# A change to a kernel

A Trainium2 kernel in raw Bass. Each change is traced through the code before it is run; then its result is given, and at the end why.

## The inputs

From the reference program:

~~~python
kernel_name = 'mk_metaformer_d1_conv_nchw128_r2_2fcd9e'
~~~

The reference program's inputs, by name, type and shape:

~~~text
x: float32 [4, 64, 32, 32]
L0_conv_offset_w: float32 [18, 64, 3, 3]
L0_conv_offset_b: float32 [18]
L0_conv_mask_w: float32 [9, 64, 3, 3]
L0_conv_mask_b: float32 [9]
L0_conv_weight: float32 [64, 64, 3, 3]
L0_conv_bn_gamma: float32 [64]
L0_conv_bn_beta: float32 [64]
L0_conv_bn_mean: float32 [64]
L0_conv_bn_var: float32 [64]
L0_ffn_sigma: float32 [16]
L0_ffn_phi: float32 [2048, 16]
L0_ffn_M_u: float32 [4, 3, 64, 64]
L0_ffn_M_phi_plus: float32 [4, 16, 64, 64]
L0_ffn_M_phi_minus: float32 [4, 16, 64, 64]
L0_ffn_log_weights: float32 [4]
L0_ffn_gumbel: float32 [4]
~~~

## The kernel

This version passes the check below. Parts that the changes do not touch are left out, as marked.

~~~python
import numpy as np
import concourse.bass as bass
from concourse import mybir
from contextlib import ExitStack
F32, F16, I32 = mybir.dt.float32, mybir.dt.float16, mybir.dt.int32
ALU, ACT, AX = mybir.AluOpType, mybir.ActivationFunctionType, mybir.AxisListType
P = 128
B, C, H, W = 4, 64, 32, 32
T = H * W
BP = B // 2
NJ = T // (2 * P)
NQ = BP * NJ
NR = 2 * NQ
BLK = 4
TAPS = 9
NOFF = 3 * TAPS
NCH = 32
ROW = 4 * C
SIDE = H + 1
PH, PW = H + 2, W + 2
K = 16
HALF = T // 2
BRANCHES = 4
HLEN = HALF + 2
HPAD = P + 2
HROW = HPAD + HALF + 2
START = 2
LN1_EPS, LN2_EPS, BN_EPS = 1e-6, 1e-5, 1e-5
U_SCALE = 32.0
PHI_SCALE = 256.0
SEGS = [(0, HALF // 8), (HALF // 8, HALF // 4), (HALF // 4, HALF // 2), (HALF // 2, HALF)]
RSQRT_SEED = float(0x5F3759DF)
TAP_HALVES = (range(0, 5), range(5, 9))
NCOL = P + 1
WARM_UP = 9
HOSTED_AT = ((3, 4, 5, 10), (11, 12, 13, 15))
def metaformer_kernel(nc, x, offset_w, offset_b, mask_w, mask_b, weight, gamma, beta, mean, var,
                      sigma, phi, m_u, m_plus, m_minus, log_weights, gumbel, ident_in, grid_in, first_row_in, out):
    ctx = ExitStack()
    with ctx:
        def sb(name, shape, dt=F32):
            return ctx.enter_context(nc.sbuf_tensor(name, shape, dt))
        def sem(name):
            return ctx.enter_context(nc.semaphore(name))
        def dram(name, shape, dt=F32):
            return nc.dram_tensor(name, shape, dt, kind="Internal").ap()
        def ap(a, offset, dims):
            return bass.AP(a.tensor, offset, dims)
        padded = dram("padded", [B, PH, PW, C])
        table = [dram(f"corner_table{i}", [2 * SIDE * SIDE, ROW]) for i in range(BP)]
        hankel = dram("filter_rows", [K, 4, HROW], F16)
        ident_swap = sb("ident_swap", [P, 3, P])
        ident, swap = ident_swap[:, 0, :], ident_swap[:, 1, :]
        fold = ident_swap[:, 2, 0:C]
        grid = sb("grid", [P, 8, NOFF])
# ... lines 56 to 63 left out
        bn_row = sb("bn_row", [P, 4, C])
        x_tok = sb("x_tok", [P, NQ, 2, 2, C])
        stat = sb("stat", [P, 6, 16])
        offs = sb("offs", [P, NQ, BLK, NOFF])
        mask = sb("mask", [P, NQ, BLK, TAPS])
        pos = sb("pos", [P, BLK, TAPS, 2])
        pos_i = sb("pos_i", [P, BLK, TAPS, 2], I32)
        corner = sb("corner", [P, BLK, TAPS, 2])
        frac = sb("frac", [P, BLK, TAPS, 2])
        anti = sb("anti", [P, BLK, TAPS, 2])
        my = sb("my", [P, 2, BLK, TAPS])
        idx_f = sb("idx_f", [P, BLK, TAPS])
        idx = sb("idx", [P, 2, BLK, TAPS], I32)
        wts = sb("wts", [P, 2, BLK, TAPS, 4])
        G = sb("G", [P, BLK, TAPS, ROW])
        V = sb("V", [P, 2, TAPS * C])
        vT = sb("vT", [P, 2, 5, P])
        y_chan = sb("y_chan", [P, P])
        expo = sb("expo", [P, 2, C])
        sil = sb("sil", [P, 2, C])
        cen = sb("cen", [P, 2, C])
        sq = sb("sq", [P, 2, C])
        st2 = sb("st2", [P, 6, 2])
        u_tok = sb("u_tok", [P, 2 * C])
        u_hi = sb("u_hi", [P, NQ, 2, 2, C], F16)
        u_lo = sb("u_lo", [P, NQ, 2, 2, C], F16)
        f_max = sb("f_max", [K, 4])
        f_diag = sb("f_diag", [K, K])
        sig = sb("sig", [P, 4, K])
        f_scale = sb("f_scale", [P, K])
        br = sb("br", [P, 10, BRANCHES])
        w_diag = sb("w_diag", [P, BRANCHES, 3, P])
        mu_raw = sb("mu_raw", [C, BRANCHES, 3 * C])
        mu = sb("mu", [P, 4, 3, C])
        u_conv = sb("u_conv", [P, 2, 2, 2, P])
        o_sb = sb("o_sb", [P, 2, 2 * P])
        filt = sb("filt", [P, K * 2 * HLEN])
        filt_h = filt[:].bitcast(F16).rearrange("s (k p h c) -> s k p h c", k=K, p=2, h=2)
        mixw = sb("mixw", [P, 4, 2, K * C])
        mixw_flat = mixw[:].rearrange("c s p k -> c (s p k)")
        late = 8 * 2 * HLEN
        m_raw = filt[:, late:late + 4096].rearrange("d (r m k e) -> d r m (k e)", r=BRANCHES, m=2, k=8)
        n_pad_flat = filt[:, late + 4096:late + 4096 + BP * PH * PW]
        n_pad = n_pad_flat.rearrange("c (b y x) -> c b y x", b=BP, y=PH)
        off_ch = filt[:, late + 6408:late + 7432].rearrange("n (b s) -> n b s", b=2)
        w_raw = filt[0:C, late + 7432:late + 8008]
        x_ch = mixw_flat[:, 0:BP * T].rearrange("c (b t) -> c b t", b=BP)
        x_rev = mixw_flat[:, BP * T:2 * BP * T].rearrange("c (b t) -> c b t", b=BP)
        w_off_dup = mixw_flat[0:NOFF, 4096:5248].rearrange("o (t h c) -> o t h c", t=TAPS, h=2)
        w_off_raw = mixw_flat[0:NOFF, 5248:5824]
        f_rows = mixw_flat[0:K, 5824:5824 + 2 * HROW].bitcast(F16).rearrange("k (p h c) -> k p h c", p=2, h=2)
        phi_sb = mixw_flat[:, 7112:7240].rearrange("s (j p k) -> s j p k", j=NJ, p=2)
        n_uT = sb("n_uT", [P, 2 * BP * (1 + HALF)])
        n_tok = n_uT[:, 0:NQ * 4 * C].rearrange("s (q b p c) -> s q b p c", q=NQ, b=2, p=2)
        uT = n_uT[:].rearrange("c (p b a) -> c p b a", p=2, b=BP)
        bank = [ctx.enter_context(nc.psum_tensor(f"bank{i}", [P, 512], F32)) for i in range(8)]
        conv_ps, acc_ps = bank[0:2], bank[2:4]
        val_ps, tail_ps, off_ps = bank[4:6], bank[6], bank[7]
        tok_ps = off_ps
        y_ps, y_chan_ps = tail_ps[:, 256:256 + 2 * C], tail_ps[:, 384:384 + P]
        s_x = [sem(f"s_x{i}") for i in range(BP)]
        s_ident, s_const, s_woff, s_w, s_bn, s_phi, s_mats, s_small = (
            sem(n) for n in ("s_ident", "s_const", "s_woff", "s_w", "s_bn", "s_phi", "s_mats", "s_small"))
        ones_ready = sem("ones_ready")
        zeroed, border_stored, padded_stored = sem("zeroed"), sem("border_stored"), [sem(f"padded_stored{i}") for i in range(BP)]
        table_stored = [sem(f"table_stored{i}") for i in range(BP)]
        x_reversed = sem("x_reversed")
        x_turned, x_copied, n_ready, n_turned, n_copied = (
            sem(n) for n in ("x_turned", "x_copied", "n_ready", "n_turned", "n_copied"))
        woff_ready, woff_turned, woff_copied = sem("woff_ready"), sem("woff_turned"), sem("woff_copied")
        w_ready, w_turned, w_copied = sem("w_ready"), sem("w_turned"), sem("w_copied")
        phi_turned, f_rows_ready, f_rows_stored = sem("phi_turned"), sem("f_rows_ready"), sem("f_rows_stored")
        diag_ready, f_scale_ready, f_scale_done = sem("diag_ready"), sem("f_scale_ready"), sem("f_scale_done")
        w_diag_ready, mats_summed, mu_summed = sem("w_diag_ready"), sem("mats_summed"), sem("mu_summed")
        mats_ready, mu_ready, uT_zeroed = sem("mats_ready"), sem("mu_ready"), sem("uT_zeroed")
        off_done, off_laid, off_turned, off_copied, mask_exp = (
            sem(n) for n in ("off_done", "off_laid", "off_turned", "off_copied", "mask_exp"))
        br_ready, br_exp = sem("br_ready"), sem("br_exp")
        idx_ready = sem("idx_ready")
        gathered = [sem(f"gathered{i}") for i in range(BLK)]
        v_ready = [sem(f"v_ready{i}") for i in range(2)]
        val_copied, y_done, y_exp, y_used, u_ready = (
            sem(n) for n in ("val_copied", "y_done", "y_exp", "y_used", "u_ready"))
        val_turned, y_convolved, y_copied = sem("val_turned"), sem("y_convolved"), sem("y_copied")
        u_turned, u_copied = sem("u_turned"), sem("u_copied")
        filt_loaded = [sem(f"filt_loaded{k}") for k in range(K)]
        conv_done = [sem(f"conv_done{i}") for i in range(2)]
        conv_copied = [sem(f"conv_copied{i}") for i in range(2)]
        pass_mixed = sem("pass_mixed")
        out_copied, out_stored = sem("out_copied"), [sem(f"out_stored{i}") for i in range(2)]
        dve_step = sem("dve_step")
        pool_marks, pe_marks, dve_marks, act_marks = (sem(f"{n}_marks") for n in ("pool", "pe", "dve", "act"))
        N_SMALL = 3
        N_MATS = 5 * BRANCHES
        block = ctx.enter_context(nc.Block())
        def load_matrices(engine, i, m):
            for r in range(BRANCHES):
                for kh in range(2):
                    engine.dma_start(m_raw[C * kh:C * kh + C, r, i, :].rearrange("d (k e) -> d k e", k=8),
                                     ap(m, (r * K + 8 * kh) * C * C, [[C, C], [C * C, 8], [1, C]])).then_inc(s_mats, 16)
        @block.sync
        def _(sp):
            sp.dma_start(ident_swap[:], ident_in).then_inc(s_ident, 16)
            for bp in range(BP):
                sp.dma_start(x_ch[:, bp, :], ap(x, bp * 2 * C * T, [[T, P], [1, T]])).then_inc(s_x[bp], 16)
            sp.dma_start(w_off_raw[0:2 * TAPS, :], ap(offset_w, 0, [[C * TAPS, 2 * TAPS], [1, C * TAPS]])).then_inc(s_woff, 16)
            sp.dma_start(w_off_raw[2 * TAPS:NOFF, :], ap(mask_w, 0, [[C * TAPS, TAPS], [1, C * TAPS]])).then_inc(s_woff, 16)
            sp.dma_start(grid[:], grid_in).then_inc(s_const, 16)
            sp.dma_start(first_row[:], first_row_in).then_inc(s_const, 16)
            sp.dma_start(off_bias[:, 0:2 * TAPS], ap(offset_b, 0, [[0, P], [1, 2 * TAPS]])).then_inc(s_const, 16)
            sp.dma_start(off_bias[:, 2 * TAPS:NOFF], ap(mask_b, 0, [[0, P], [1, TAPS]])).then_inc(s_const, 16)
            sp.dma_start(phi_sb, ap(phi, 0, [[2 * K, P], [2 * P * K, NJ], [1, 2 * K]]).rearrange("s j (p k) -> s j p k", p=2)
                         ).then_inc(s_phi, 16)
            sp.wait_ge(zeroed, 1)
            edge = PW * C
            for b in range(B):
                for r in (0, PH - 1):
                    sp.dma_start(ap(padded, (b * PH + r) * edge, [[edge // 16, 16], [1, edge // 16]]),
                                 zeros[0:16, :]).then_inc(border_stored, 16)
            for col in (0, PW - 1):
                sp.dma_start(ap(padded, edge + col * C, [[PH * edge, B], [edge, H], [1, C]]),
                             zeros[:, 0:C]).then_inc(border_stored, 16)
            load_matrices(sp, 0, m_plus)
            sp.wait_ge(border_stored, 16 * (2 * B + 2))
            def store_table(bp):
                sp.wait_ge(n_ready, bp + 1)
                for j in range(NJ):
                    for b2 in range(2):
                        b = 2 * bp + b2
                        dst = ap(padded, ((b * PH + 1 + H - 8 * (j + 1)) * PW + 1) * C, [[edge, 8], [2 * C, 16], [1, 2 * C]])
                        sp.dma_start(dst, n_tok[:, 4 * bp + j, b2].rearrange("s p c -> s (p c)")).then_inc(padded_stored[bp], 16)
                sp.wait_ge(padded_stored[bp], 16 * 2 * NJ)
                for b2 in range(2):
                    for cy in range(2):
                        sp.dma_start(ap(table[bp], b2 * SIDE * SIDE * ROW + cy * 2 * C, [[SIDE * ROW, SIDE], [ROW, SIDE], [1, 2 * C]]),
                                     ap(padded, ((2 * bp + b2) * PH + cy) * edge, [[edge, SIDE], [C, SIDE], [1, 2 * C]])
                                     ).then_inc(table_stored[bp], 16)
            def load_filters(ks):
                for k in ks:
                    sp.dma_start(filt_h[:, k].rearrange("s p h c -> s (p h) c"),
                                 ap(hankel, k * 4 * HROW + HPAD - 2 - (P - 1), [[1, P], [HROW, 4], [1, HLEN]])
                                 ).then_inc(filt_loaded[k], 16)
            store_table(0)
            sp.wait_ge(f_rows_ready, 1)
            sp.dma_start(ap(hankel, 0, [[4 * HROW, K], [1, 4 * HROW]]), f_rows.rearrange("k p h c -> k (p h c)")
                         ).then_inc(f_rows_stored, 16)
            sp.wait_ge(f_rows_stored, 16)
# ... lines 211 to 217 left out
        def _(pool):
# ... lines 219 to 221 left out
            for bp in range(BP):
                pool.wait_ge(table_stored[bp], 16 * 4)
                for q in range(4 * bp, 4 * bp + 4):
                    pool.wait_ge(idx_ready, q + 1)
                    for k in range(BLK):
                        pool.wait_ge(v_ready[k % 2], START + 2 * q + k // 2 - 1)
                        pool.sem_inc(pool_marks, 1)
                        for tap in range(TAPS):
                            pool.indirect_dma_start(
                                G[:, k, tap, :], None, table[bp],
                                bass.IndirectOffsetOnAxis(ap=idx[:, q % 2, k, tap:tap + 1], axis=0)
                            ).then_inc(gathered[k], 16)
        @block.vector
        def _(dve):
            steps = [0]
            def link(ins):
                steps[0] += 1
                ins.then_inc(dve_step, 1)
                dve.wait_ge(dve_step, steps[0])
            def rsqrt(y, v, t):
                link(dve.tensor_scalar(t.bitcast(I32), v.bitcast(I32), 1, None, ALU.logical_shift_right))
                link(dve.tensor_scalar(y.bitcast(I32), t.bitcast(I32), -1.0, RSQRT_SEED, ALU.mult, ALU.add))
                for _ in range(3):
                    link(dve.scalar_tensor_tensor(t, y, -0.5, y, ALU.mult, ALU.mult))
                    link(dve.tensor_tensor(t, t, v, ALU.mult))
                    link(dve.scalar_tensor_tensor(y, t, 1.5, y, ALU.add, ALU.mult))
# ... lines 248 to 258 left out
            def normalise_pixels(bp):
                qs = slice(4 * bp, 4 * bp + 4)
                xs = x_tok[:, qs].rearrange("s q p b c -> s (q p b) c")
                ns = n_tok[:, qs, :, ::-1].rearrange("s q b p c -> s q p b c")
                tmp = V[:].rearrange("s b n -> s (b n)")[:, 0:16 * C].rearrange("s (g c) -> s g c", c=C)
# ... lines 264 to 277 left out
            def offsets(bp):
                dve.wait_ge(off_turned, bp + 1)
                for b2 in range(2):
                    dst = offs[:, 4 * bp:4 * bp + 4, b2::2, :].rearrange("s (g j) p n -> s g (j p) n", g=2)
                    src = off_ps[:, 256 * b2:256 * b2 + 256].rearrange("s (m g n) -> s g m n", m=4, g=2)
                    last = dve.tensor_tensor(dst, grid[:].rearrange("s (g m) n -> s g m n", g=2), src[:, :, :, 0:NOFF], ALU.subtract)
                last.then_inc(off_copied, 1)
                dve.wait_ge(off_copied, bp + 1)
            def masks(bp):
                m = mask[:, 4 * bp:4 * bp + 4].rearrange("s q k t -> s (q k t)")
                dve.wait_ge(mask_exp, bp + 1)
                link(dve.tensor_scalar(m, m, 1.0, None, ALU.add))
                link(dve.reciprocal(m, m))
# ... lines 291 to 312 left out
            def branch_logits():
                dve.wait_ge(s_small, 16 * N_SMALL)
                link(dve.tensor_tensor(br[:, 2, :], br[:, 0, :], br[:, 1, :], ALU.add))
                link(dve.tensor_reduce(br[:, 3, 0:1], br[:, 2, :], AX.X, ALU.max))
                dve.tensor_scalar(br[:, 4, :], br[:, 2, :], br[:, 3, 0:1], None, ALU.subtract).then_inc(br_ready, 1)
                for r in range(BRANCHES):
                    dve.memset(br[:, 8, r:r + 1], float(BRANCHES - r))
# ... lines 320 to 340 left out
            def spectrum_scales():
                rsqrt(sig[:, 1, :], sig[:, 0, :], sig[:, 2, :])
                link(dve.tensor_tensor(sig[:, 1, :], sig[:, 1, :], sig[:, 0, :], ALU.mult))
                rsqrt(sig[:, 3, :], sig[:, 1, :], sig[:, 2, :])
                link(dve.tensor_tensor(sig[:, 3, :], sig[:, 3, :], sig[:, 1, :], ALU.mult))
# ... lines 346 to 361 left out
            def filter_rows():
                dve.wait_ge(phi_turned, 1)
                for par in range(2):
                    last = dve.tensor_reduce(f_max[:, 2 + par:3 + par], val_ps[par][0:K, :], AX.X, ALU.max, apply_absolute_value=True)
                link(last)
                link(dve.tensor_tensor(f_max[:, 0:1], f_max[:, 2:3], f_max[:, 3:4], ALU.max))
# ... lines 368 to 374 left out
                link(dve.reciprocal(f_max[:, 2:3], f_max[:, 1:2]))
                dve.tensor_scalar(f_diag[:], ident[0:K, 0:K], f_max[:, 2:3], None, ALU.mult).then_inc(diag_ready, 1)
            def weigh(q, p, b2):
                k = 2 * p + b2
                dve.wait_ge(gathered[k], 16 * TAPS * (q + 1))
                g = G[:, k].rearrange("s t (n c) -> s (t n) c", c=C)
                w = wts[:, q % 2, k].rearrange("s t n -> s (t n)").unsqueeze(2).broadcast_to([P, 4 * TAPS, C])
                link(dve.tensor_tensor(g, g, w, ALU.mult))
                link(dve.tensor_tensor(G[:, k, :, 0:2 * C], G[:, k, :, 0:2 * C], G[:, k, :, 2 * C:4 * C], ALU.add))
                if b2 == 0:
                    dve.wait_ge(val_turned, START + 2 * q + p)
                dve.tensor_tensor(V[:, b2].rearrange("s (t c) -> s t c", c=C), G[:, k, :, 0:C], G[:, k, :, C:2 * C], ALU.add
                                  ).then_inc(v_ready[b2], 1)
            def activate(q, p):
                r = 2 * q + p
                x2 = x_tok[:, q, p]
                dve.wait_ge(y_exp, r + 1)
                link(dve.tensor_scalar(expo[:], expo[:], 1.0, None, ALU.add))
                link(dve.reciprocal(sil[:], expo[:]))
                dve.tensor_tensor(sil[:], y_ps.rearrange("s (b c) -> s b c", b=2), sil[:], ALU.mult).then_inc(y_used, 1)
                dve.wait_ge(y_used, START + r + 1)
                link(dve.tensor_tensor(x2, x2, sil[:], ALU.add))
            def normalise(q, p):
                r = 2 * q + p
                x2 = x_tok[:, q, p]
                hi, lo = u_hi[:, q, :, p], u_lo[:, q, :, p]
                u = u_tok[:].rearrange("s (b c) -> s b c", b=2)
# ... lines 402 to 413 left out
            def finish(q, p):
                activate(q, p)
                normalise(q, p)
# ... lines 417 to 433 left out
            dve.wait_ge(n_turned, 4)
            dve.wait_ge(padded_stored[1], 16 * 2 * NJ)
            dve.memset(uT[:, :, :, 0:1], 0.0).then_inc(uT_zeroed, 1)
            dve.wait_ge(f_scale_ready, 1)
# ... lines 438 to 445 left out
            weigh(1, 0, 1)
            for q in range(1, NQ):
                if q + 1 < NQ:
                    positions(q + 1)
                weigh(q, 1, 0)
                finish(q, 0)
                weigh(q, 1, 1)
                if q + 1 < NQ:
                    weigh(q + 1, 0, 0)
                finish(q, 1)
                if q + 1 < NQ:
                    weigh(q + 1, 0, 1)
        @block.scalar
        def _(act):
            for i, v in enumerate((sigma, log_weights, gumbel)):
                dst = sig[:, 0, :] if i == 0 else br[:, i - 1, :]
                act.dma_start(dst, ap(v, 0, [[0, P], [1, K if i == 0 else BRANCHES]])).then_inc(s_small, 16)
            act.dma_start(w_raw, ap(weight, 0, [[C * TAPS, C], [1, C * TAPS]])).then_inc(s_w, 16)
            for i, v in enumerate((gamma, var)):
                act.dma_start(bn_col[:, i:i + 1], ap(v, 0, [[1, C], [1, 1]])).then_inc(s_bn, 16)
            for i, v in enumerate((gamma, beta, mean, var)):
                act.dma_start(bn_row[C:C + 1, i, :], ap(v, 0, [[C, 1], [1, C]])).then_inc(s_bn, 16)
            for s in (u_copied, *conv_copied):
                act.sem_inc(s, START)
            act.wait_ge(ones_ready, 1)
            act.activation(f_max[:, 0:1], ones[:, 0:1], ACT.Exp)
            for g in range(4):
                bp, jj = divmod(g, 2)
                act.wait_ge(x_turned, g + 1)
                act.copy(x_tok[:, 4 * bp + 2 * jj:4 * bp + 2 * jj + 2].rearrange("s q p b c -> s (q p b c)"),
                         bank[g][:]).then_inc(x_copied, 1)
            act.wait_ge(woff_turned, 1)
            act.wait_ge(zeroed, 2)
            act.copy(w_off[:, :, 0:NOFF], bank[6][:, 0:TAPS * NOFF].rearrange("c (t n) -> c t n", t=TAPS)).then_inc(woff_copied, 1)
            load_matrices(act, 1, m_minus)
            for r in range(BRANCHES):
                act.dma_start(mu_raw[:, r, :].rearrange("d (i e) -> d i e", i=3),
                              ap(m_u, r * 3 * C * C, [[C, C], [C * C, 3], [1, C]])).then_inc(s_mats, 16)
            def lay_out_normalised(bp):
                for jj in range(2):
                    act.wait_ge(n_turned, 2 * bp + jj + 1)
                    for p in range(2):
                        last = act.copy(n_pad[:, bp, 17 - 16 * jj:33 - 16 * jj, 2 - p:2 - p + W - 1:2],
                                        bank[2 + jj][:, 256 * p:256 * p + 256].rearrange("c (y x) -> c y x", x=16))
                    last.then_inc(n_copied, 1)
            def lay_out_offsets(bp):
                act.wait_ge(off_done, bp + 1)
                if bp:
                    act.wait_ge(off_turned, bp)
                act.copy(off_ch[:, 0, :], bank[0][:])
                act.copy(off_ch[:, 1, :], bank[1][:]).then_inc(off_laid, 1)
            def exp_masks(bp):
                act.wait_ge(off_copied, bp + 1)
                qs = slice(4 * bp, 4 * bp + 4)
                act.activation(mask[:, qs].rearrange("s q k t -> s (q k) t"),
                               offs[:, qs].rearrange("s q k n -> s (q k) n")[:, :, 2 * TAPS:NOFF], ACT.Exp).then_inc(mask_exp, 1)
# ... lines 502 to 507 left out
            for r in range(BRANCHES):
                for b in range(4):
                    act.wait_ge(mats_summed, 4 * r + b + 1)
                    act.copy(mixw[:, 3 - r, b // 2, 512 * (b % 2):512 * (b % 2) + 512], bank[b][:]).then_inc(mats_ready, 1)
                act.wait_ge(mu_summed, r + 1)
                act.copy(mu[:, 3 - r].rearrange("d i e -> d (i e)"), bank[6][:, 0:3 * C]).then_inc(mu_ready, 1)
            lay_out_normalised(1)
            lay_out_offsets(1)
            act.wait_ge(w_turned, 1)
            act.copy(w_main[:, 0:4, :], bank[6][:, 0:4 * C].rearrange("k (t o) -> k t o", t=4))
            act.copy(w_main[0:C, 4, :], bank[6][0:C, 4 * C:5 * C]).then_inc(w_copied, 1)
            def copy_values(r):
                act.wait_ge(val_turned, START + r + 1)
                for b2 in range(2):
                    act.copy(vT[:, b2, 0:4, :], val_ps[b2][:].rearrange("k (m s) -> k m s", m=4))
                act.copy(vT[0:C, :, 4, :], tail_ps[0:C, 0:256].rearrange("k (b s) -> k b s", b=2)).then_inc(val_copied, 1)
            def copy_convolved(r):
                act.wait_ge(y_convolved, r + 1)
                act.copy(y_chan[:], y_chan_ps).then_inc(y_copied, 1)
            def exp_y(r):
                act.wait_ge(y_done, r + 1)
                act.wait_ge(y_used, START + r)
                act.activation(expo[:], y_ps.rearrange("s (b c) -> s b c", b=2), ACT.Exp, scale=-1.0).then_inc(y_exp, 1)
            def copy_tokens(r):
                q, p = divmod(r, 2)
                act.wait_ge(u_turned, START + r + 1)
                act.copy(uT[:, p, q // NJ, 1 + P * (q % NJ):1 + P * (q % NJ) + P],
                         tok_ps[:, 0:P]).then_inc(u_copied, 1)
            copy_values(0)
            copy_convolved(0)
            exp_y(0)
            exp_masks(1)
            act.wait_ge(uT_zeroed, 1)
            copy_tokens(0)
            copy_values(1)
            copy_convolved(1)
            exp_y(1)
            copy_tokens(1)
            act.wait_ge(f_scale_done, 1)
            def copy_products(n, k):
                for b2 in range(2):
                    act.wait_ge(conv_done[b2], K * n + k + 1)
                    if n % NJ == 0:
                        act.activation(u_conv[:, k % 2, b2], conv_ps[b2][:, 0:2 * P].rearrange("c (p a) -> c p a", p=2), ACT.Copy,
                                       scale=f_scale[:, k:k + 1]).then_inc(conv_copied[b2], 1)
                        continue
                    for src in range(2):
                        half = slice(C * src, C * src + C)
                        c = conv_ps[b2][half, :]
                        first, stride = ((1, NCOL), (NCOL, 1 - NCOL))[src]
                        c = bass.AP(c.tensor, c.offset + first, [c.ap[0], [stride, 2], [1, P]])
                        last = act.activation(u_conv[half, k % 2, b2], c, ACT.Copy, scale=f_scale[half, k:k + 1])
                    last.then_inc(conv_copied[b2], 1)
            for n in range(NQ):
                for k in range(K):
                    copy_products(n, k)
                    if n == NQ - 1:
                        continue
                    for p, (values_at, y_at, turn_at, tokens_at) in enumerate(HOSTED_AT):
                        r = 2 * n + 2 + p
                        if k == values_at:
                            copy_values(r)
                        if k == y_at:
                            copy_convolved(r)
                        if k == turn_at:
                            exp_y(r)
                        if k == tokens_at:
                            copy_tokens(r)
                act.wait_ge(pass_mixed, n + 1)
                if n >= 2:
                    act.wait_ge(out_stored[n % 2], 16 * (n // 2))
                act.copy(o_sb[:, n % 2, :].rearrange("e (a p) -> e p a", p=2),
                         acc_ps[n % 2][:, 0:2 * P].rearrange("e (p a) -> e p a", p=2)).then_inc(out_copied, 1)
                act.wait_ge(out_copied, n + 1)
                act.dma_start(ap(out, (n // NJ) * 2 * C * T + 2 * P * (n % NJ), [[T, P], [1, 2 * P]]),
                              o_sb[:, n % 2, :]).then_inc(out_stored[n % 2], 16)
            for stored in out_stored:
                act.wait_ge(stored, 16 * NQ // 2)
        @block.tensor
        def _(pe):
            for s in (val_turned, u_turned):
                pe.sem_inc(s, START)
            pe.wait_ge(s_ident, 16)
            for g in range(4):
                bp, jj = divmod(g, 2)
                if jj == 0:
                    pe.wait_ge(x_reversed, bp + 1)
                for j2 in range(2):
                    for p in range(2):
                        t = T - 255 - 256 * (2 * jj + j2) - p
                        last = pe.transpose(bank[g][:, P * (2 * j2 + p):P * (2 * j2 + p) + P], x_rev[:, bp, t:t + 255:2], ident)
                last.then_inc(x_turned, 1)
            pe.wait_ge(woff_ready, 1)
            for t in range(TAPS):
                last = pe.transpose(bank[6][:, NOFF * t:NOFF * t + NOFF], w_off_dup[:, t].rearrange("o h c -> o (h c)"),
                                    ident[0:NOFF, 0:NOFF])
            last.then_inc(woff_turned, 1)
            pe.wait_ge(s_phi, 16)
            for par in range(2):
                for j in range(NJ):
                    last = pe.transpose(val_ps[par][0:K, P * j:P * j + P], phi_sb[:, j, par, :], ident)
            last.then_inc(phi_turned, 1)
            def keep_warm(n):
                for _ in range(n):
                    pe.matmul(bank[6][:, 0:3 * P], ident, ident_swap[:].rearrange("s m c -> s (m c)"), start=True, stop=True)
            def turn_normalised(bp):
                pe.wait_ge(n_ready, bp + 1)
                pe.wait_ge(x_copied, 4)
                if bp:
                    pe.wait_ge(mats_ready, 4 * BRANCHES)
                for jj in range(2):
                    for j2 in range(2):
                        for p in range(2):
                            for b2 in range(2):
                                last = pe.matmul(bank[2 + jj][C * b2:C * b2 + C, 256 * p + P * (1 - j2):256 * p + P * (1 - j2) + P],
                                                 n_tok[:, 4 * bp + 2 * jj + j2, b2, 1 - p, :], ident, start=True, stop=True)
                    last.then_inc(n_turned, 1)
            def convolve_offsets(bp):
# ... lines 626 to 629 left out
                for t in range(len(TAP_HALVES[0])):
                    for b2 in range(2):
                        for tg in range(2):
# ... lines 633 to 636 left out
                            for jj in range(2):
                                half = slice(C * b2, C * b2 + C)
                                y0, x0 = 18 - 16 * jj - dy, 2 - dx
                                a = n_pad[half, bp, y0:y0 + 16, x0:x0 + W - 1:2]
                                a = bass.AP(a.tensor, a.offset, [a.ap[0], [1, 2], *a.ap[1:]])
                                group = NCH * (2 * tg + jj)
                                last = pe.matmul(bank[b2][group:group + NCH, :], w_off[half, tap, :], a,
                                                 start=(t == 0), stop=(tap == TAP_HALVES[tg][-1]))
                last.then_inc(off_done, 1)
            def turn_offsets(bp):
                pe.wait_ge(off_laid, bp + 1)
                if bp:
                    pe.wait_ge(off_copied, bp)
                for b2 in range(2):
                    for j2 in range(2):
                        for p in range(2):
                            col = 64 * (4 * b2 + 2 * j2 + p)
                            src = 256 * (1 - p) + P * (1 - j2)
                            last = pe.matmul(off_ps[:, col:col + 64], off_ch[:, b2, src:src + P], fold, start=True, stop=True)
                last.then_inc(off_turned, 1)
            pe.wait_ge(woff_copied, 1)
# ... lines 658 to 664 left out
            for r in range(BRANCHES):
                for p in range(2):
                    for kh in range(2):
                        rows = slice(C * kh, C * kh + C)
                        b = 2 * p + kh
                        if r:
                            pe.wait_ge(mats_ready, 4 * (r - 1) + b + 1)
                        pe.matmul(bank[b][:], w_diag[rows, r, 0, :], m_raw[rows, r, 0],
                                  start=(r == 0), stop=False, skip_group_check=True)
                        pe.matmul(bank[b][:], w_diag[rows, r, 1 + p, :], m_raw[rows, r, 1],
                                  start=False, stop=(r == BRANCHES - 1), skip_group_check=True).then_inc(mats_summed, 1)
                if r:
                    pe.wait_ge(mu_ready, r)
                pe.matmul(bank[6][:, 0:3 * C], w_diag[0:C, r, 0, :], mu_raw[:, r, :], start=(r == 0),
                          stop=(r == BRANCHES - 1), skip_group_check=True).then_inc(mu_summed, 1)
            turn_normalised(1)
            convolve_offsets(1)
# ... lines 682 to 684 left out
            for m in range(5):
                rows = min(P, (TAPS - 2 * m) * C)
                last = pe.transpose(bank[6][0:rows, C * m:C * m + C], w_scaled[:, P * m:P * m + rows], ident[0:C, 0:C])
            last.then_inc(w_turned, 1)
            pe.wait_ge(diag_ready, 1)
            pe.wait_ge(off_copied, BP)
            pe.matmul(off_ps[:, 0:K], ones[:], f_diag[:], start=True, stop=True).then_inc(f_scale_ready, 1)
            def turn_values(r):
                for b2 in range(2):
                    pe.wait_ge(v_ready[b2], START + r + 1)
                pe.wait_ge(y_used, START + r)
                for b2 in range(2):
                    for m in range(4):
                        pe.transpose(val_ps[b2][:, P * m:P * m + P], V[:, b2, P * m:P * m + P], ident)
                    last = pe.transpose(tail_ps[0:C, P * b2:P * b2 + P], V[:, b2, 4 * P:4 * P + C], ident)
                last.then_inc(val_turned, 1)
            def convolve_values(r):
                pe.wait_ge(val_copied, r + 1)
                pe.sem_inc(pe_marks, 1)
                for m in range(5):
                    rows = min(P, (TAPS - 2 * m) * C + 1)
                    for b2 in range(2):
                        last = pe.matmul(y_chan_ps[C * b2:C * b2 + C, :], w_main[0:rows, m, :], vT[0:rows, b2, m, :],
                                         start=(m == 0), stop=(m == 4))
                last.then_inc(y_convolved, 1)
            def turn_convolved(r):
                pe.wait_ge(y_copied, r + 1)
                pe.transpose(y_ps, y_chan[:], ident).then_inc(y_done, 1)
            def turn_tokens(r):
                pe.wait_ge(u_ready, r + 1)
                pe.wait_ge(u_copied, START + r)
                pe.matmul(tok_ps[:, 0:P], u_tok[:], swap, start=True, stop=True).then_inc(u_turned, 1)
            pe.wait_ge(w_copied, 1)
            pe.wait_ge(ones_ready, 2)
            pe.wait_ge(f_scale_done, 1)
            for r in range(2):
                turn_values(r)
                convolve_values(r)
                turn_convolved(r)
                turn_tokens(r)
            for n in range(NQ):
                bp, j = divmod(n, NJ)
                seg0, nseg = unit_ranges(j)
                acc = acc_ps[n % 2]
                ranges = [(s, max(SEGS[s][0], P * j) - P * j, min(SEGS[s][1], P * j + P) - P * j)
                          for s in range(seg0, seg0 + nseg)]
                def convolve(k):
                    if n == 0:
                        pe.wait_ge(filt_loaded[k], 16)
                    for b2 in range(2):
                        pe.wait_ge(conv_copied[b2], START + K * n + k)
                        if j == 0:
                            for e, (u, part) in enumerate(((u_hi, 0), (u_hi, 1), (u_lo, 0))):
                                for src in range(2):
                                    h = filt_h[:, k, src, part, 2 - src:2 - src + P]
                                    h = bass.AP(h.tensor, h.offset, [h.ap[0], [(1, -1)[src] * 2 * HLEN + src, 2], [1, P]])
                                    last = pe.matmul(conv_ps[b2][C * src:C * src + C, 0:2 * P].rearrange("c (p a) -> c p a", p=2),
                                                     u[:, NJ * bp, b2, src], h, start=(e == 0), stop=(e == 2))
                            last.then_inc(conv_done[b2], 1)
                            continue
                        for j2 in range(j + 1):
                            c0 = 1 + P * (j - j2)
                            for e, (u, part) in enumerate(((u_hi, 0), (u_hi, 1), (u_lo, 0))):
                                h = filt_h[:, k, :, part, c0:c0 + NCOL]
                                last = pe.matmul(conv_ps[b2][:, 0:2 * NCOL].rearrange("c (t a) -> c t a", t=2),
                                                 u[:, NJ * bp + j2, b2].rearrange("s p c -> s (p c)"), h,
                                                 start=(j2 == 0 and e == 0), stop=(j2 == j and e == 2))
                        last.then_inc(conv_done[b2], 1)
                def mix(k):
                    for b2 in range(2):
                        pe.wait_ge(conv_copied[b2], START + K * n + k + 1)
                    pe.sem_inc(pe_marks, 1)
                    for s, a0, a1 in ranges:
                        for p in range(2):
                            for b2 in range(2):
                                last = pe.matmul(acc[C * b2:C * b2 + C, P * p + a0:P * p + a1], mixw[:, s, p, C * k:C * k + C],
                                                 u_conv[:, k % 2, b2, p, a0:a1], start=False, stop=False,
                                                 skip_group_check=True)
                    return last
                if n >= 2:
                    pe.wait_ge(out_copied, n - 1)
                pe.wait_ge(u_copied, START + 2 * n + 2)
                for p in range(2):
                    pe.matmul(acc[:, P * p:P * p + P], x_tok[:, n, p].rearrange("s b c -> s (b c)"), swap,
                              start=p == 0, stop=False, skip_group_check=True)
                for lag in range(3):
                    (src, shift), (src1, shift1) = [((p - lag) % 2, (p - lag) // 2) for p in range(2)]
                    for s, a0, a1 in ranges:
                        for b2 in range(2):
                            half = slice(C * b2, C * b2 + C)
                            u = uT[half, src, bp, 1 + P * j + shift + a0:1 + P * j + shift + a1]
                            u = bass.AP(u.tensor, u.offset, [u.ap[0], [(src1 - src) * BP * (1 + HALF) + shift1 - shift, 2], u.ap[-1]])
                            pe.matmul(acc[half, 0:2 * P].rearrange("e (p a) -> e p a", p=2)[:, :, a0:a1], mu[half, s, lag, :], u,
                                      start=False, stop=False, skip_group_check=True)
                for k in range(K):
                    convolve(k)
                    if k:
                        mix(k - 1)
                    if n == NQ - 1:
                        continue
                    for p, (values_at, y_at, turn_at, tokens_at) in enumerate(HOSTED_AT):
                        r = 2 * n + 2 + p
                        if k == values_at:
                            turn_values(r)
                        if k == y_at:
                            convolve_values(r)
                        if k == turn_at:
                            turn_convolved(r)
                        if k == tokens_at:
                            turn_tokens(r)
                mix(K - 1).then_inc(pass_mixed, 1)
def unit_ranges(j):
    hit = [s for s, (a, b) in enumerate(SEGS) if a < P * (j + 1) and b > P * j]
    return hit[0], len(hit)
_INS = ['x', 'L0_conv_offset_w', 'L0_conv_offset_b', 'L0_conv_mask_w', 'L0_conv_mask_b', 'L0_conv_weight',
        'L0_conv_bn_gamma', 'L0_conv_bn_beta', 'L0_conv_bn_mean', 'L0_conv_bn_var', 'L0_ffn_sigma', 'L0_ffn_phi',
        'L0_ffn_M_u', 'L0_ffn_M_phi_plus', 'L0_ffn_M_phi_minus', 'L0_ffn_log_weights', 'L0_ffn_gumbel']
def constants():
    s = P - 1 - np.arange(P)
    grid = np.zeros((P, 2 * NJ, NOFF), np.float32)
    for j in range(NJ):
        for p in range(2):
            for t in range(TAPS):
                grid[:, 2 * j + p, 2 * t] = H + 1 - (8 * j + s // 16 + t // 3)
                grid[:, 2 * j + p, 2 * t + 1] = W + 1 - (2 * (s % 16) + p + t % 3)
    first = np.array([k % 2 * SIDE * SIDE for k in range(BLK)], np.float32)
    return {"ident": np.stack([np.eye(P), np.eye(P)[::-1], np.tile(np.eye(C), (2, 2))], 1).astype(np.float32), "grid": grid, "first_row": np.tile(first, (P, 1))}
def kernel(**inputs):
    import numpy as _np
    import concourse.bacc as _bacc
    from concourse import mybir as _mybir
    from concourse.bass_utils import run_bass_kernel_spmd as _run
    nc = _bacc.Bacc("TRN2", target_bir_lowering=False, num_devices=1)
    arrays, args = {}, []
    for name, a in [(n, inputs[n]) for n in _INS] + list(constants().items()):
        a = _np.ascontiguousarray(a)
        arrays[f"in_{name}_dram"] = a
        args.append(nc.dram_tensor(f"in_{name}_dram", a.shape, _mybir.dt.from_np(a.dtype), kind="ExternalInput").ap())
    args.append(nc.dram_tensor("out_0_dram", (B, C, H, W), _mybir.dt.float32, kind="ExternalOutput").ap())
    metaformer_kernel(nc, *args)
    r = _run(nc, [arrays], core_ids=[0])
    return r.results[0]["out_0_dram"]
~~~

## The check

Each version is built for the chip and then run in the instruction-level simulator with its race detector on. The run must end, and the outputs must be finite and agree with the reference within bounds. A version can fail by a data race, a semaphore race, a deadlock, NaN or inf, wrong values, a read of memory that it has not written, or a refusal by the build. The simulator fills memory that was never written with NaN and refuses most reads of bytes that still belong to an earlier tile.

## Change 1, to the kernel above

~~~diff
--- before.py
+++ after.py
@@ -97,6 +97,7 @@
         mu = sb("mu", [P, 4, 3, C])
         u_conv = sb("u_conv", [P, 2, 2, 2, P])
         o_sb = sb("o_sb", [P, 2, 2 * P])
+        mixed = sb("mixed", [P, 2, P])
         filt = sb("filt", [P, K * 2 * HLEN])
         filt_h = filt[:].bitcast(F16).rearrange("s (k p h c) -> s k p h c", k=K, p=2, h=2)
         mixw = sb("mixw", [P, 4, 2, K * C])
@@ -149,7 +150,7 @@
         filt_loaded = [sem(f"filt_loaded{k}") for k in range(K)]
         conv_done = [sem(f"conv_done{i}") for i in range(2)]
         conv_copied = [sem(f"conv_copied{i}") for i in range(2)]
-        pass_mixed = sem("pass_mixed")
+        pass_mixed, mixed_copied, pass_turned = sem("pass_mixed"), sem("mixed_copied"), sem("pass_turned")
         out_copied, out_stored = sem("out_copied"), [sem(f"out_stored{i}") for i in range(2)]
         dve_step = sem("dve_step")
         pool_marks, pe_marks, dve_marks, act_marks = (sem(f"{n}_marks") for n in ("pool", "pe", "dve", "act"))
@@ -558,9 +559,20 @@
                         c = bass.AP(c.tensor, c.offset + first, [c.ap[0], [stride, 2], [1, P]])
                         last = act.activation(u_conv[half, k % 2, b2], c, ACT.Copy, scale=f_scale[half, k:k + 1])
                     last.then_inc(conv_copied[b2], 1)
+            def store_pass(n):
+                act.wait_ge(pass_turned, n + 1)
+                if n >= 2:
+                    act.wait_ge(out_stored[n % 2], 16 * (n // 2))
+                act.copy(o_sb[:, n % 2, :].rearrange("e (a p) -> e p a", p=2),
+                         acc_ps[n % 2][:, 2 * P:4 * P].rearrange("e (p a) -> e p a", p=2)).then_inc(out_copied, 1)
+                act.wait_ge(out_copied, n + 1)
+                act.dma_start(ap(out, (n // NJ) * 2 * C * T + 2 * P * (n % NJ), [[T, P], [1, 2 * P]]),
+                              o_sb[:, n % 2, :]).then_inc(out_stored[n % 2], 16)
             for n in range(NQ):
                 for k in range(K):
                     copy_products(n, k)
+                    if n and k == 1:
+                        store_pass(n - 1)
                     if n == NQ - 1:
                         continue
                     for p, (values_at, y_at, turn_at, tokens_at) in enumerate(HOSTED_AT):
@@ -574,13 +586,8 @@
                         if k == tokens_at:
                             copy_tokens(r)
                 act.wait_ge(pass_mixed, n + 1)
-                if n >= 2:
-                    act.wait_ge(out_stored[n % 2], 16 * (n // 2))
-                act.copy(o_sb[:, n % 2, :].rearrange("e (a p) -> e p a", p=2),
-                         acc_ps[n % 2][:, 0:2 * P].rearrange("e (p a) -> e p a", p=2)).then_inc(out_copied, 1)
-                act.wait_ge(out_copied, n + 1)
-                act.dma_start(ap(out, (n // NJ) * 2 * C * T + 2 * P * (n % NJ), [[T, P], [1, 2 * P]]),
-                              o_sb[:, n % 2, :]).then_inc(out_stored[n % 2], 16)
+                act.copy(mixed[:], acc_ps[n % 2][:, 0:2 * P].rearrange("e (b a) -> e b a", b=2)).then_inc(mixed_copied, 1)
+            store_pass(NQ - 1)
             for stored in out_stored:
                 act.wait_ge(stored, 16 * NQ // 2)
         @block.tensor
@@ -722,6 +729,14 @@
                 convolve_values(r)
                 turn_convolved(r)
                 turn_tokens(r)
+            def turn_pass(n):
+                pe.wait_ge(mixed_copied, n + 1)
+                for p in range(2):
+                    half = slice(C * p, C * p + C)
+                    for b2 in range(2):
+                        last = pe.matmul(acc_ps[n % 2][C * b2:C * b2 + C, 2 * P + P * p:3 * P + P * p], ident[half, half],
+                                         mixed[half, b2, :], start=False, stop=False, skip_group_check=True)
+                last.then_inc(pass_turned, 1)
             for n in range(NQ):
                 bp, j = divmod(n, NJ)
                 seg0, nseg = unit_ranges(j)
@@ -756,16 +771,15 @@
                     pe.sem_inc(pe_marks, 1)
                     for s, a0, a1 in ranges:
                         for p in range(2):
-                            for b2 in range(2):
-                                last = pe.matmul(acc[C * b2:C * b2 + C, P * p + a0:P * p + a1], mixw[:, s, p, C * k:C * k + C],
-                                                 u_conv[:, k % 2, b2, p, a0:a1], start=False, stop=False,
-                                                 skip_group_check=True)
+                            last = pe.matmul(acc[C * p:C * p + C, 0:2 * P].rearrange("e (b a) -> e b a", b=2)[:, :, a0:a1],
+                                             mixw[:, s, p, C * k:C * k + C], u_conv[:, k % 2, :, p, a0:a1],
+                                             start=False, stop=False, skip_group_check=True)
                     return last
                 if n >= 2:
                     pe.wait_ge(out_copied, n - 1)
                 pe.wait_ge(u_copied, START + 2 * n + 2)
                 for p in range(2):
-                    pe.matmul(acc[:, P * p:P * p + P], x_tok[:, n, p].rearrange("s b c -> s (b c)"), swap,
+                    pe.matmul(acc[:, 2 * P + P * p:3 * P + P * p], x_tok[:, n, p].rearrange("s b c -> s (b c)"), swap,
                               start=p == 0, stop=False, skip_group_check=True)
                 for lag in range(3):
                     (src, shift), (src1, shift1) = [((p - lag) % 2, (p - lag) // 2) for p in range(2)]
@@ -774,12 +788,14 @@
                             half = slice(C * b2, C * b2 + C)
                             u = uT[half, src, bp, 1 + P * j + shift + a0:1 + P * j + shift + a1]
                             u = bass.AP(u.tensor, u.offset, [u.ap[0], [(src1 - src) * BP * (1 + HALF) + shift1 - shift, 2], u.ap[-1]])
-                            pe.matmul(acc[half, 0:2 * P].rearrange("e (p a) -> e p a", p=2)[:, :, a0:a1], mu[half, s, lag, :], u,
+                            pe.matmul(acc[half, 2 * P:4 * P].rearrange("e (p a) -> e p a", p=2)[:, :, a0:a1], mu[half, s, lag, :], u,
                                       start=False, stop=False, skip_group_check=True)
                 for k in range(K):
                     convolve(k)
                     if k:
                         mix(k - 1)
+                    if n and k == 1:
+                        turn_pass(n - 1)
                     if n == NQ - 1:
                         continue
                     for p, (values_at, y_at, turn_at, tokens_at) in enumerate(HOSTED_AT):
@@ -793,6 +809,7 @@
                         if k == tokens_at:
                             turn_tokens(r)
                 mix(K - 1).then_inc(pass_mixed, 1)
+            turn_pass(NQ - 1)
 def unit_ranges(j):
     hit = [s for s, (a, b) in enumerate(SEGS) if a < P * (j + 1) and b > P * j]
     return hit[0], len(hit)
~~~

### Trace

1. Diff walk, effects only.
 - Adds SBUF `mixed` [128, 2, 128] fp32, 1,024 bytes per partition.
 - Adds semaphores `mixed_copied` and `pass_turned`.
 - Scalar: adds `store_pass(n)`, which reads `acc_ps[n % 2][:, 256:512]`, copies to `o_sb` and stores. It is called at `n and k == 1` for n-1 and once after the loop.
 - Scalar: the pass end now copies acc columns 0:256 to `mixed`; the `out_stored` and `out_copied` waits move into `store_pass`.
 - Tensor: adds `turn_pass(n)`, four 64-row matmuls from `mixed` into acc columns 256:512.
 - `mix`: output rows are now chosen by p, columns by (b, a); one matmul covers both batches.
 - The x_tok and mu matmuls move to columns 256:512.
 - `turn_pass` calls: at k == 1 of passes 1..7, and after the loop.

2. Space. The printed tensors before the change sum in bytes as follows. G 36864, filt 65792, mixw 32768, x_tok 8192, n_uT 8208, u_hi+u_lo 8192, w_diag 6144, vT 5120, V 4608, u_conv 4096, offs 3456, mu_raw+mu 6144, o_sb 2048. The small ones: ident_swap 1536, grid 864, bn_row 1024, stat 384, mask 1152, five position tiles 1440, my 288, idx_f 144, idx 288, wts 1152, y_chan 512, expo..sq 2048, st2 48, u_tok 512, f_max/f_diag/sig/f_scale 400, br 160. Total 203,584. The left-out lines 56 to 63 hold zeros, ones, off_bias, first_row, w_off, w_main, w_scaled and bn_col; their uses suggest about 6,000 bytes. With `mixed` that gives about 210,600, against about 208 KiB usable (the Trainium skill, SBUF). The exact sum cannot be formed, but about 2.3 KB seems left. Two more semaphores stay within the 256 on the core, of which some are reserved.

3. Is the new `mix` operand shape right? `u_conv` is [P, k2, b2, p, P], so `u_conv[:, k % 2, :, p, a0:a1]` is [128, 2, a] with step 256 between batches. The output `acc[C*p:C*p+C, 0:256]` viewed as (b a) and sliced is [64, 2, a]. Weights are [128, 64]. At most 256 columns go to one bank. Output partitions start at 0 or 64. Shapes agree.

4. Does the arithmetic give the old result? Old: row 64*b2+e, column 128*p+a received mixw[s,p,k] times u_conv[b2,p,a]. New: row 64*p+e, column 128*b2+a receives that same product. `mixed[half, b2, :]` for half p therefore holds the result for (p, b2). `turn_pass` writes it to rows 64*b2 and columns 256+128*p through `ident[half, half]`, a 64x64 identity for both halves (diagonal block of the 128 identity). `store_pass` reads 256:512 as (p a), matching where x_tok and mu now land. Values agree.

5. Written bits. At pass n the p = 0 x_tok matmul has `start=p == 0` and 128 output partitions, so the bank's bits clear in all four quadrants and columns 256:384 become set. p = 1 finds 384:512 clear and overwrites. The mu matmuls add. Could `mix(0)` add onto the previous pass in columns 0:256? Its `start=False` meets clear bits, since the start matmul of this pass cleared the whole bank, so it overwrites. For j = 0 the ranges are (0, 0, 64) and (1, 64, 128), disjoint, each meeting clear bits first. For j = 1, range (2, 0, 128); j = 2 and 3, range (3, 0, 128). Every column of `acc[:, 0:256]` is written in rows of both p. mix(1..15) add. `turn_pass` meets set bits in 256:512 and adds.

6. Can a start clear the bits before `turn_pass(n-1)` runs? turn_pass(n-1) runs at k = 1 of pass n into bank (n-1)%2. That bank's next start is in pass n+1, later on the same engine. Pass n's start touches the other bank.

7. Reuse of acc. Pass n+1 starts after `pe.wait_ge(out_copied, n)` from the line `if n >= 2: pe.wait_ge(out_copied, n - 1)`. For pass 2: out_copied >= 1, given by store_pass(0) in pass 1 at k = 1. For pass 7: out_copied >= 6, store_pass(5) in pass 6. The `mixed` copy of the same bank precedes that store on Scalar, and turn_pass waited for `mixed_copied`, so both readers are finished. Does Scalar ever read a bank that TensorE writes? The mixed copy of pass n overlaps pass n+1's writes to the other bank, and turn_pass(n) waits mixed_copied >= n+1. store_pass(n) reads after pass_turned >= n+1. The bank-wide accesses are ordered.

8. Single-buffered `mixed`. Pass n+1's copy overwrites it. Before that, Scalar executed `act.wait_ge(pass_turned, n + 1)` in store_pass(n) at k = 1, and that increment sits on the last of the four matmuls; MATMULs complete in order. The overwrite is ordered after the reads.

9. Deadlock, pass 1. TensorE: convolve(0) needs conv_copied 18, met by copy_products(0, 15). convolve(1) needs 19, after Scalar passes `pass_mixed >= 1` (already incremented by mix(15)), copies `mixed`, then copies product 0. mix(0) needs 19. turn_pass(0) needs mixed_copied 1, already given. Scalar: copy_products(1, 1) needs conv_done from convolve(1), issued before turn_pass(0); then store_pass(0) needs pass_turned 1. No cycle. Pass 4 has the same shape with mixed_copied 4. Pass 7: both calls stand before `if n == NQ - 1: continue`, so turn_pass(6) and store_pass(6) run; afterwards mixed copy 7, turn_pass(7), store_pass(7). Hosted stages start at k = 3, clear of k = 1.

10. Stores. store_pass(2) waits out_stored[0] >= 16, from store 0; store_pass(7) waits out_stored[1] >= 48, from stores 1, 3, 5. Only one store per semaphore is in flight at each wait. The DMA waits out_copied >= n+1. The final wait is 64 on each, four stores each.

11. u_conv reuse. mix now reads both batches in one matmul; it waits both conv_copied first. copy_products(n, k) overwrites slot k%2 after conv_done of convolve(k), which follows mix(k-2) on TensorE.

12. Row tiles in turn_pass. (p0, b0) and (p1, b0) come from row tiles 0 and 64 and write the same bank and quadrants 0-1, with no wait between. The Trainium skill's PSUM page says different row tiles of one tiling mode writing one bank × quadrant together raise a collision on silicon. The columns differ (256:384 against 384:512), which does not excuse it there. The old mu matmuls use two row tiles in one bank too, but in different quadrants. Whether the simulator counts overlap inside TensorE is not stated; program-order completion would make these ordered there. This stays a residual risk of a reported bank conflict.

13. Weighing. Values, bits, waits and bank turns close. First in risk is step 12, then space. The riskiest new access otherwise is the reuse of `mixed`, closed by `act.wait_ge(pass_turned, n + 1)`. The forecast is a pass.

Verdict before the run: it passes the check (chance of passing: 86 in 100).

### Result

The version failed with a data race.

~~~text
PsumBankConflict: PSUM bank conflict (core 0): PE WRITE(bank2) and the earlier PE WRITE(bank2) both use PSUM bank 2, partitions 0-31, and nothing orders them: the earlier instruction is PE instruction #598 and engine PE is only synchronized with PE instructions through #583. PSUM collision: two Tensor Engine matmuls from different row tiles (stationary operands at SBUF partitions 0 and 64, tiling mode 64x64) write the same PSUM bank quadrant (partitions 0-63 and 0-63) without ordering. The PE array runs different row tiles of one tiling mode concurrently; on trn2 this is NRT error 1004 (PSUM_COLLISION) at 4 or more fp32 columns per matmul and silently wrong sums at 1-2 columns.
Prior Instruction I-4376 :  PE Matmult wait:S[mixed_copied]>=1 out=[dt.float32@bank2_set+256:[[512, 64], [1, 128]]] in=[dt.float32@mixed_set:[[256, 64], [1, 128]], dt.float32@ident_swap_set:[[384, 64], [1, 64]]] start_tensor_calc=False stop_tensor_calc=False tile_size=(64, 64) tile_position=(0, 0) 
Current Instruction I-4378 :  PE Matmult out=[dt.float32@bank2_set+384:[[512, 64], [1, 128]]] in=[dt.float32@mixed_set+16384:[[256, 64], [1, 128]], dt.float32@ident_swap_set+24640:[[384, 64], [1, 64]]] start_tensor_calc=False stop_tensor_calc=False tile_size=(64, 64) tile_position=(64, 0) 
~~~

## Trying a fix

Step 12 found this fault. Its pair in `turn_pass(0)` is I-4376 and I-4378: operands at SBUF partitions 0 and 64, outputs at bank2 columns 256 and 384. Each matmul must occupy all row tiles; `ident[:, half]` with all of `mixed` supplies that without another wait.

~~~diff
--- before.py
+++ after.py
@@ -735,6 +735,6 @@
                     half = slice(C * p, C * p + C)
                     for b2 in range(2):
-                        last = pe.matmul(acc_ps[n % 2][C * b2:C * b2 + C, 2 * P + P * p:3 * P + P * p], ident[half, half],
-                                         mixed[half, b2, :], start=False, stop=False, skip_group_check=True)
+                        last = pe.matmul(acc_ps[n % 2][C * b2:C * b2 + C, 2 * P + P * p:3 * P + P * p], ident[:, half],
+                                         mixed[:, b2, :], start=False, stop=False, skip_group_check=True)
                 last.then_inc(pass_turned, 1)
             for n in range(NQ):
~~~

Each of the four matmuls now contracts 128 rows, so no two start in different row tiles. The zeros of `ident[:, half]` drop the other 64 rows, and `mixed` is fully written and finite, so each result is unchanged. Space, counts and waits stay as they were. The remaining risk is a fault later in the passes that the first report hid; the written bits and the reuse of `mixed` recount as sound. A pass is likely. Chance of passing: 91 in 100.

The patched version passed the check.

The run confirms that the one hunk clears the conflict and that the values hold; the patched version was not run on a chip. The patch cures the fault and gives up only the row tiling of the four matmuls in each `turn_pass`. One phrase of the try is too strong: "must occupy all row tiles". A wait between the p = 0 and p = 1 matmuls would also have ordered them.

## Why change 1 failed

The Trainium skill's PSUM and TensorE pages decide the case: different row tiles of one tiling mode run concurrently and may not write one bank × quadrant together. The skill measured error 1004 at 4 or more columns, and these write 128, so a chip would be harmed too. Before the change, `mix` and the x_tok matmuls used all 128 rows, and the mu matmuls paired each row half with its own output half, `acc[half, ...]`.

The trace in hindsight. Step 12 named the exact pair and the rule, then left the matter as "a residual risk", supposing that "program-order completion would make these ordered there". That assumption is false. The Trainium skill says that MATMULs of different tiles overlap in the array while still finishing in order, and it asks software to synchronise row tiles that write one bank. The loop in `turn_pass` gives each p both output halves on every schedule, so the forecast should have been a failure.

Step 7's "The bank-wide accesses are ordered" holds between Scalar and TensorE, which is all that it compared; it is false of TensorE against itself. Step 13's "Values, bits, waits and bank turns close" fails with it, since no wait stands between the two row tiles. Steps 2, 3, 4 and 10 recount correctly: the printed tensors in step 2 do sum to 203,584 bytes, and the patched version keeps that structure and passes.

To carry over. When a change adds matmuls whose operands have 64 rows or fewer, list each one's operand start partition and output quadrants. Two different row tiles of one tiling mode that write one bank quadrant without a wait between them can collide, even in disjoint columns on one engine.
